# A change to a kernel

A Trainium2 kernel in raw Bass. Each change is traced through the code before it is run; then its result is given, and at the end why.

## The inputs

From the reference program:

~~~python
kernel_name = 'mk_recurrent_d2_jaxref_r8_048c99'
~~~

The reference program's inputs, by name, type and shape:

~~~text
L0_attn_x: float32 [8, 256, 256]
L0_attn_Wq: float32 [256, 256]
L0_attn_bq: float32 [256]
L0_attn_Wk: float32 [256, 256]
L0_attn_bk: float32 [256]
L0_attn_Wv: float32 [256, 256]
L0_attn_bv: float32 [256]
L0_attn_Wo: float32 [256, 256]
L0_attn_bo: float32 [256]
L0_ffn_router_weight: float32 [8, 256]
L0_ffn_gate_up_proj: float32 [8, 352, 256]
L0_ffn_down_proj: float32 [8, 256, 176]
L0_ffn_sh_gate_w: float32 [704, 256]
L0_ffn_sh_up_w: float32 [704, 256]
L0_ffn_sh_down_w: float32 [256, 704]
L0_ffn_shared_gate_w: float32 [1, 256]
L1_attn_w_qkv: float32 [256, 768]
L1_attn_b_qkv: float32 [768]
L1_attn_w_proj: float32 [256, 256]
L1_attn_b_proj: float32 [256]
L1_ffn_gate_w: float32 [16, 256]
L1_ffn_w1: bfloat16 [16, 176, 256]
L1_ffn_w2: bfloat16 [16, 256, 176]
L1_ffn_w3: bfloat16 [16, 176, 256]
L1_ffn_sw1: bfloat16 [352, 256]
L1_ffn_sw2: bfloat16 [256, 352]
L1_ffn_sw3: bfloat16 [352, 256]
~~~

## The kernel

This version passes the check below. Parts that the changes do not touch are left out, as marked.

~~~python
from contextlib import ExitStack
import concourse.bass as bass
from concourse import mybir
F32 = mybir.dt.float32
F32R = mybir.dt.float32r
BF16 = mybir.dt.bfloat16
F16 = mybir.dt.float16
U32 = mybir.dt.uint32
ALU = mybir.AluOpType
ACT = mybir.ActivationFunctionType
AX = mybir.AxisListType
ds = bass.ds
P = 128
D = 256
KT = D // P
SEQ = 256
CH = 512
TPC = CH // P
H, HD = 16, 16
# ... lines 20 to 34 left out
COUNT_BANK = (6, 3)
MAX_BANK, PROJECT_BANK, TAIL_BANK = 7, (3, 6), 3
# ... lines 37 to 39 left out
NSEQ = 8
SLOPE_ROW, MAX_ROW, ALL_ROWS, BLOCK_ROWS = 96, 99, 101, 109
# ... lines 42 to 44 left out
EXPERTS = (E0, E1)
ROWS = (E0 * INNER, E1 * INNER)
FULL = (ROWS[0] // P, ROWS[1] // P)
SHARED = (6, 3)
HALF = 64
UPPER = slice(HALF, P)
SLOTS = (2 * 2048 // P + E0 - 1, 2 * 2048 // P + E1 - 1)
PIECES = 6
XRING = 8
ROW = 264
UNUSED = 2 * 2048
YRING = 4
RETS = 8
ROUND = 8388608.0
def kv_bank(i, t):
    return 4 + 2 * t if i == 0 and t < 2 else 2 * (t % 2)
def after(n):
    return n + 1
def tile(L, n):
    return n + L * SLOTS[0]
def item(L, n):
    return n + L * 4 * SHARED[0]
def chunk(L, n):
    return n + L * 4
def half(L, n):
    return n + L * 8
def token(L, n):
    return n + L * 16
def once(L, n):
    return n + L
def landings(L, j, ring, total):
# ... lines 76 to 81 stand in the diff
    for s in sems:
        eng.sem_inc(s, 1)
def n_tiles(rows):
    return -(-rows // P)
def two_block_kernel(nc, x_in, cf_in, cb_in, a0_in, c0_in, r0_in, w0_in, a1_in, c1_in, r1_in, w1_in, spread_in, out):
    NCH = x_in.shape[0] // CH
    NTOK = x_in.shape[0] // P
    NT = {0: w0_in.shape[0], 1: w1_in.shape[0]}
    MASKS = 2 * P
    VR = D + E1
    KVR = 2 * D + G0
    WO0 = 512 + KT * KVR
    WO1 = 1024 + KT * VR
    SMAX = max(SLOTS)
    slots_dram = [nc.dram_tensor(f"slots_{L}", (SLOTS[L] * P, (D, ROW)[L]), F32, kind="Internal").ap() for L in range(2)]
    parts_dram = nc.dram_tensor("projection_parts", (NCH, 2, 4, 2, HD, H, SEQ), BF16, kind="Internal").ap()
    slope_rows_dram = nc.dram_tensor("slope_rows", (MAX_ROW - SLOPE_ROW, H, SEQ), BF16, kind="Internal").ap()
    position_rows_dram = nc.dram_tensor("position_rows", (ALL_ROWS - SLOPE_ROW, H, SEQ), BF16, kind="Internal").ap()
    blocks_dram = nc.dram_tensor("block_rows", (2, BLOCK_ROWS - ALL_ROWS, SEQ), BF16, kind="Internal").ap()
    results_dram = nc.dram_tensor("results0", (SLOTS[0] * P, D), F32, kind="Internal").ap()
    returned_dram = nc.dram_tensor("results_by_token", (UNUSED + YRING * P, D), F32, kind="Internal").ap()
    with ExitStack() as ctx:
        def sb(name, shape, dt):
            return ctx.enter_context(nc.sbuf_tensor(name, shape, dt))
        def sem(name):
            return ctx.enter_context(nc.semaphore(name))
        def both(name):
            return sem(f"{name}_0"), sem(f"{name}_1")
        def ring(name, n):
            return [sem(f"{name}_{k}") for k in range(n)]
        PS = [ctx.enter_context(nc.psum_tensor(f"bank{b}", [P, 512], F32)) for b in range(8)]
# ... lines 113 to 173 left out
        kn = tb("kn", [P, TPC, D], F32)
        vo = tb("vo", [P, TPC, 2, VO], F32)
        kvm = tb("kvm", [P, 2, 2, VO], F32)
        den = tb("den", [P, TPC, H, 1], F32)
        rden = tb("rden", [P, TPC, H, 1], F32)
        an = tb("an", [P, TPC, D], F32)
# ... lines 180 to 215 left out
        QS, KS = {}, {}
        gu1 = tb("gu1", [P, KT, 2, ROWS[1]], BF16)
        v1 = tb("v1", [P, TPC, H, 2 * HD], F32)
# ... lines 219 to 271 left out
        scratch = s_free[:, 3 * TPC * D:], s_free[:, 10 * D:]
        top0 = scratch[0][:, 7 * NTOK * E0:7 * NTOK * E0 + NTOK].rearrange("p (t e) -> p t e", e=1)
        routes = (Routing(E0, scratch[0], scratch[0][:, 6 * NTOK * E0:7 * NTOK * E0],
                          s_free[0:1, 2 * TPC * D:2 * TPC * D + own[0]].rearrange("p (t e) -> p t e", e=E0)),
# ... lines 276 to 289 left out
        slots_set, owners_set, scattered = sem("slots_set"), sem("owners_set"), both("rows_scattered")
# ... lines 291 to 301 left out
        s_hh, s_hl, s_down, s_res = sem("shared_hh"), sem("shared_hl"), sem("shared_down"), sem("shared_result")
# ... lines 303 to 362 left out
        def _(sp):
            xv = x_in.rearrange("(t p) d -> p t d", p=P)
            def load_x(c, landed):
                sp.dma_start(x[:, c * TPC:(c + 1) * TPC, :], xv[:, c * TPC:(c + 1) * TPC, :]).then_inc(landed, 16)
# ... lines 367 to 375 left out
            for r in range(2):
                for part in range(2):
                    row = 64 * r + 3 * HD + part
                    sp.dma_start(slopes[slope_rows, part, r * H // 2:(r + 1) * H // 2],
                                 cf_in[row, C_SLOPE:C_SLOPE + H // 2].partition_broadcast(3)).then_inc(biases_and_slopes_landed, 16)
# ... lines 381 to 389 left out
            def first_slots(L):
                sp.wait_ge(scattered[L], 16 * 2 * NTOK)
# ... lines 392 to 496 left out
            sp.wait_ge(combined, NTOK - TPC)
# ... lines 498 to 518 left out
            load_sequence(NSEQ - 1)
            w1_rows = w1_in.rearrange("n p c -> (n p) c")[0:ROWS[1], :].rearrange("(e i) c -> i e c", i=INNER)
            sp.wait_ge(st_ps, after(12 * (NSEQ - 2)))
# ... lines 522 to 531 left out
            for c in range(NCH):
                for r in range(2):
                    row = r * NTOK * P + c * CH
                    sp.dma_start(rets1[:, TPC * c:TPC * c + TPC, r, :],
                                 returned_dram[row:row + CH, :].rearrange("(t p) d -> p t d", p=P))\
# ... lines 537 to 543 left out
        def _(pool):
# ... lines 545 to 564 left out
            pool.affine_select(own_keys, own_keys, [[1, SEQ]], ALU.is_ge, 0.0, base=0, channel_multiplier=-32)\
                .then_inc(rows_set, 1)
            pool.wait_ge(rows_set, 2)
            pool.affine_select(later_keys, later_keys, [[1, SEQ]], ALU.is_ge, -1e30, base=0, channel_multiplier=-32)\
                .then_inc(rows_set, 1)
            pool.wait_ge(rows_set, 4)
            pool.affine_select(own_keys, own_keys, [[-1, SEQ]], ALU.is_ge, 0.0, base=31, channel_multiplier=32)\
                .then_inc(rows_set, 1)
            def scatter_row(L, t, r):
                at = slot_of[:, r * NTOK + t:r * NTOK + t + 1]
                pool.indirect_dma_start(out=slots_dram[L], out_offset=bass.IndirectOffsetOnAxis(ap=at, axis=0),
                                        in_=(xn, xn_rows)[L][:, t, :], in_offset=None).then_inc(scattered[L], 16)
            def scatter(together):
                pool.wait_ge(slots_set, 1)
                pool.wait_ge(s_xn, NTOK)
                for n in range(2 * NTOK):
                    if n and n % together == 0:
                        pool.wait_ge(scattered[0], 16 * n)
                    scatter_row(0, n // 2, n % 2)
            def labels_of(r):
                if r:
                    pool.wait_ge(scattered[1], 16 * NTOK)
                else:
                    pool.wait_ge(slots_set, 2)
                    pool.wait_ge(s_xn, token(1, NTOK))
                    pool.wait_ge(s_zeroed[1], 32 * SLOTS[1])
                pool.wait_ge(labels_set, 2 * r + 1)
                pool.iota(labels[:, :, 0].bitcast(U32), [[P, NTOK]], base=r * NTOK * P,
                          channel_multiplier=1).then_inc(labels_set, 1)
                pool.wait_ge(labels_set, 2 * r + 2)
# ... lines 595 to 603 stand in the diff
            def zero_later_keys(bb, g):
                for part, (done, exps, queries_) in enumerate(((2, exps0, slice(0, P)), (3, exps1, slice(0, P)))):
                    pool.wait_ge(exd, after(12 * bb + 3 * g + done))
                    own = exps[:, g % 2, :, queries_]
                    pool.affine_select(own, own, [[0, 4], [1, P]], ALU.is_ge, 0.0, base=0, channel_multiplier=-1)\
                        .then_inc(exps_masked, 1)
            def low_part(j):
                pool.wait_ge(part_mid, after(j + 1))
                pool.wait_ge(part_low, after(j))
                if j == 6:
                    pool.wait_ge(x_done, 2 * NCH)
                if j == 4:
                    for t in range(NTOK - RETS, NTOK):
                        pool.wait_ge(rets_landed[t % RETS], 2 * landings(0, t, RETS, NTOK))
                pool.tensor_tensor(part_of(j, 2), by_sequence(rest_of(j)), part_of(j, 1), ALU.subtract)\
                    .then_inc(part_low, 1)
            def attention(u):
                for g in range(4):
# ... lines 622 to 630 stand in the diff
                    pool.wait_ge(ys_stored[n], 16 * len(range(n, SLOTS[0], YRING)))
                for t in range(NTOK):
                    if t >= RETS:
                        pool.wait_ge(combined, t - RETS + 1)
                    if t and t % paced == 0:
                        pool.wait_ge(rets_landed[(t - 1) % RETS], 2 * landings(0, t - 1, RETS, NTOK))
                    for r in range(2):
                        at = slot_of[:, r * NTOK + t:r * NTOK + t + 1]
                        pool.indirect_dma_start(out=rets[0][:, t % RETS, r, :], out_offset=None, in_=results_dram,
                                                in_offset=bass.IndirectOffsetOnAxis(ap=at, axis=0))\
                            .then_inc(rets_landed[t % RETS], 16)
            pool.wait_ge(s_xn, NTOK)
            pool.memset(dnh0.bitcast(F32)[:, :, 1, :], 0.0).then_inc(s_zero, 1)
            pool.memset(dnl0.bitcast(F32)[:, :, 1, :], 0.0).then_inc(s_zero, 1)
            pool.wait_ge(s_zeroed[0], 16)
            scatter(8)
            pool.wait_ge(scattered[0], 16 * 2 * NTOK)
            pool.wait_ge(s_ps[0], 2 * NCH)
            pool.memset(hs0[:, :, INNER:D], 0.0).then_inc(pads_set, 1)
            pool.wait_ge(pads_set, 1)
            pool.wait_ge(biases_and_slopes_landed, 112)
            pool.memset(position_row[SLOPE_ROW:ALL_ROWS], 1.0).then_inc(rows_set, 1)
            pool.wait_ge(rows_set, 6)
            pool.tensor_copy(position_row[SLOPE_ROW:MAX_ROW], key_pos[SLOPE_ROW:MAX_ROW]).then_inc(rows_set, 1)
            pool.wait_ge(rows_set, 7)
            pool.wait_ge(slopes_set, 1)
            for a in range(2):
                ins = pool.tensor_copy(slope_row[SLOPE_ROW:MAX_ROW].rearrange("p (t r a) n -> p a t r n", r=2, a=2)[:, a],
                                       slopes[SLOPE_ROW:MAX_ROW, 5, :].rearrange("p (r a t) -> p a t r", r=2, a=2)[:, a]
                                       .unsqueeze(3).to_broadcast([3, H // 4, 2, 64]))
# ... lines 661 to 678 left out
            for u in range(NSEQ):
                attention(u)
            pool.wait_ge(s_ps[1], after(NSEQ))
# ... lines 682 to 688 left out
        def _(pe):
            prime(pe, [s_ps[1], proj_ps, v_ps, sm_ps, mt_ps, st_ps, pv_ps, on_ps, at_ps])
            pe.wait_ge(s_cf, 16)
            def out_projection(L, bank, a, t0, w, acol):
                for t in range(2):
                    for m in range(2):
                        mm = pe.matmul(PS[bank][:, t * D:(t + 1) * D], a[:, m, (t0 + t) * P:(t0 + t + 1) * P],
# ... lines 696 to 698 left out
            def front(L, c, halves=range(KT)):
# ... lines 700 to 702 left out
                if 0 in halves and (L or c):
                    pe.wait_ge(s_xn, token(L, TPC * c + TPC))
# ... lines 705 to 708 left out
                if L and c == 2:
                    pe.wait_ge(s_res, 2 * NCH)
# ... lines 711 to 713 left out
                for k in halves:
                    if L and c == NCH - 1 and k:
                        pe.wait_ge(xt_sb, half(1, 2 * c + 1))
                    elif L and c:
                        pe.wait_ge(xt_sb, half(L, 2 * c - 2 + k + 1))
                    elif c >= 2:
                        pe.wait_ge(xt_sb, half(L, 2 * c - 4 + k + 1))
                    for t in range(TPC):
                        if L == 0 and c == 0 and k == 0:
                            pe.wait_ge(s_xn, t + 1)
                        mm = pe.transpose(PS[banks[k]][:, t * P:(t + 1) * P], xn[:, TPC * c + t, k * P:(k + 1) * P],
                                          ident)
                    mm.then_inc(xt_ps, 1)
            def router(L, c):
# ... lines 728 to 731 left out
                bank = PS[1 if L == 0 else 6 if c < 2 else TAIL_BANK]
                for t in range(TPC * c, TPC * c + TPC):
                    at = t if L == 0 else t % TPC
                    for k in range(KT):
                        w0_ = base + k * (KVR, VR)[L] + D
                        mm = pe.matmul(bank[:, at * n:(at + 1) * n], xt[:, k, t * P:(t + 1) * P],
# ... lines 738 to 740 left out
            def counts(L):
                e, chosen, bank = EXPERTS[L], routes[L].chosen, PS[COUNT_BANK[L]]
# ... lines 743 to 745 left out
                pe.matmul(bank[:, 0:NTOK * e], before_t[:], flat, start=True, stop=False, skip_group_check=True)
                for t in range(NTOK):
                    mm = pe.matmul(bank[:, (t + 1) * e:(NTOK + 1) * e].rearrange("p (t e) -> p t e", e=e), ones_t[:],
# ... lines 749 to 759 left out
            def keys_values(i, t):
                if t < 2:
                    if i == 0:
                        pe.wait_ge(xt_sb, 2 * NCH)
                    elif t == 0:
# ... lines 765 to 767 left out
                elif i:
                    pe.wait_ge(kv_sb, 4 * i + t - 1)
                elif t == 2:
# ... lines 771 to 774 left out
                bank0, tok = kv_bank(i, t), (TPC * i + t) * P
                for bank, c in ((bank0, 0), (bank0 + 1, D + G0)):
                    for k in range(KT):
                        w0_ = 512 + k * KVR + c
                        mm = pe.matmul(PS[bank][:, 0:D], xt[:, k, tok:tok + P], a0[:, w0_:w0_ + D],
# ... lines 780 to 819 left out
                if more:
                    keys_values(i + 1, 0)
                    keys_values(i + 1, 1)
                attended_transposes(i)
                if more:
                    keys_values(i + 1, 2)
                    keys_values(i + 1, 3)
                for b in range(2):
                    pe.wait_ge(aT_sb, 2 * i + b + 1)
                    out_projection(0, 6 + b, aT, 2 * b, a0, WO0)
            def shared_gates(L, k):
                c, n = k // SHARED[L], k % SHARED[L]
                g, u = PS[2 * (k % 2)], PS[2 * (k % 2) + 1]
                if n == 0:
                    pe.wait_ge(xs_hi, chunk(L, c + 1))
                    pe.wait_ge(xs_lo, chunk(L, c + 1))
                if k >= 2:
                    pe.wait_ge(s_h, item(L, k - 1))
                if L == 0 and c == 0:
                    pe.wait_ge(sw_hi, n + 1)
                    pe.wait_ge(sw_lo, n + 1)
                both_ = L == 0 and packed(k)
                for out_, col, ready in ((g, 0, sg_ps), (u, KT * P, su_ps))[0:1 if both_ else 2]:
                    if L == 0:
                        terms = [(swh[n], xx, kt) for kt in range(KT) for xx in (xh0[c % 2], xl0[c % 2])]
                        terms += [(swl[n], xh0[c % 2], kt) for kt in range(KT)]
                    else:
                        terms = [(shared_w[:, n, :], xx[:, c % 2], kt) for kt in range(KT) for xx in (xh16, xl16)]
                    for at, (w, xx, kt) in enumerate(terms):
                        mm = pe.matmul(out_[:], w[:, col + kt * P:col + (kt + 1) * P], xx[:, kt, :],
# ... lines 850 to 856 stand in the diff
                if L:
                    return (shared_d[:, n, :],)
                rows = inner_rows(L, n)
                return swh[n][rows, 2 * KT * P:WCOLS], swl[n][rows, 2 * KT * P:WCOLS]
            def shared_down_high(L, k):
# ... lines 862 to 869 stand in the diff
                        pe.matmul(y_bank(L, c, t), hh[L][inner_rows(L, n), k % 2, t * P:(t + 1) * P], w,
                                  start=(n == 0 and t % 2 == 0 and at == 0), stop=False, skip_group_check=True)
            def add_second_results(c):
                pe.wait_ge(back_landed[c], 32)
                for t in range(TPC):
                    pe.matmul(y_bank(1, c, t), ident, rets1[:, TPC * c + t, 1, :], start=False, stop=False,
                              skip_group_check=True)
            def shared_down_low(L, k):
                c, n = k // SHARED[L], k % SHARED[L]
                if L and c and n == SHARED[L] - 1:
                    add_second_results(c)
                pe.wait_ge(s_hl, item(L, k + 1))
                for t in range(TPC):
                    mm = pe.matmul(y_bank(L, c, t), hl[L][inner_rows(L, n), k % 2, t * P:(t + 1) * P],
                                   down_weights(L, n)[0],
                                   start=False, stop=(n == SHARED[L] - 1), skip_group_check=True)
                mm.then_inc(s_down, 1)
            def shared(L, chunks, between, begun=False, amid=None):
                items = [SHARED[L] * c + n for c in chunks for n in range(SHARED[L])]
                if not begun:
                    shared_gates(L, items[0])
                waiting = None
                for k in items:
                    if k + 1 in items:
                        shared_gates(L, k + 1)
                    if amid:
                        amid(k)
                    if waiting is not None:
# ... lines 898 to 904 stand in the diff
            def rows_in(L, j):
                if j >= 2:
                    pe.wait_ge(xg_lo, tile(L, j - 1))
                pe.wait_ge(xg_landed[j % XRING], landings(L, j, XRING, SLOTS[0]))
                for k in range(KT):
                    mm = pe.transpose(PS[j % 2][:, k * P:(k + 1) * P], xg[:, j % XRING, k * P:(k + 1) * P], ident)
                mm.then_inc(xg_ps, 1)
            def expert_gates(L, j, expert):
                if j >= 2:
                    pe.wait_ge(eh_set, tile(L, j - 1))
                if L == 0 and j == 0:
                    pe.wait_ge(w_lo, 2 * KT)
                pe.wait_ge(xg_hi, tile(L, j + 1))
                pe.wait_ge(xg_lo, tile(L, j + 1))
                out_ = PS[2 + j % 2][:, 0:2 * INNER].rearrange("p (g i) -> p g i", g=2)
                for a, w in ((xgh0, guh0), (xgl0, guh0), (xgh0, gul0)) if L == 0 else ((xgh1, gu1), (xgl1, gu1)):
                    for k in range(KT):
                        mm = pe.matmul(out_, a[:, j % 2, k * P:(k + 1) * P], w[:, k, :, ds(expert * INNER, INNER)],
                                       start=(a is xgh[L] and w is (guh0, gu1)[L] and k == 0),
                                       stop=(k == KT - 1 and (w is gul0 or a is xgl1)))
                mm.then_inc(eg_ps, 1)
            def expert_hT(L, j):
                if j >= 2:
                    pe.wait_ge(et_lo, tile(L, j - 1))
                if j == 0:
                    pe.wait_ge(pads_set, once(L, 1))
                pe.wait_ge(eh_set, tile(L, j + 1))
                for k in range(2):
                    mm = pe.transpose(PS[4 + j % 2][:, k * P:(k + 1) * P], hs[L][:, j % 2, k * P:(k + 1) * P], ident)
                mm.then_inc(et_ps, 1)
# ... lines 935 to 988 left out
            def project(j, bank):
                i, kind, half_ = j // 4, j % 2, j % 4 // 2
                for k in range(KT):
                    w0_ = kind * 512 + k * D + half_ * P
                    mm = pe.matmul(PS[bank][:], a1[:, w0_:w0_ + P], xt[:, k, i * CH:(i + 1) * CH],
# ... lines 994 to 1002 left out
            def scores(bb, p):
                g, part = p // 3, p % 3
                bank, q, k = PS[6 + p % 2], QS[bb % 3][0:MAX_ROW], KS[bb % 3][0:MAX_ROW]
# ... lines 1006 to 1013 left out
                elif p == 1:
# ... lines 1015 to 1018 left out
                for n in range(heads):
                    h = column(4 * g + 2 * (part % 2) + n)
                    pe.matmul(bank[:, n * keys:(n + 1) * keys], q[:, h, qt * P:(qt + 1) * P], k[:, h, 0:keys],
                              start=(n == 0), stop=False, skip_group_check=True)
                pe.matmul(bank[:].rearrange("p (n k) -> p n k", n=heads)[:, :, qt * P:(qt + 1) * P], identb,
# ... lines 1024 to 1030 left out
            def scores_T(bb, g):
# ... lines 1032 to 1036 left out
                for part in range(3):
                    bank = PS[part]
                    heads, queries_, kt = (2, SEQ, 0) if part < 2 else (4, P, 1)
                    pe.wait_ge(exd, after(max(12 * bb + 3 * g + part - 2, 0)))
                    for n in range(heads):
                        h = column(4 * g + 2 * (part % 2) + n)
                        mm = pe.matmul(bank[:, n * queries_:(n + 1) * queries_], k[:, h, kt * P:(kt + 1) * P],
                                       q[:, h, kt * P:SEQ], start=(n == 0), stop=True, skip_group_check=True)
                    mm.then_inc(st_ps, 1)
            def weighted_values(bb, g):
# ... lines 1047 to 1051 left out
                t0 = 2 * (bb % 2)
                for r in range(2):
                    for p in range(2):
                        j = 2 * p + r
                        o_ = PS[4 + g // 2][32 * j:32 * j + 32, (g % 2) * 256:(g % 2) * 256 + 256]
                        pe.matmul(o_, v1[:, t0, 4 * g + j, :], exps0[:, g % 2, j, :], start=(g % 2 == 0), stop=False,
                                  skip_group_check=True)
                        mm = pe.matmul(o_[:, P:2 * P], v1[:, t0 + 1, 4 * g + j, :], exps1[:, g % 2, j, :], start=False,
                                       stop=True, skip_group_check=True)
                mm.then_inc(pv_ps, 1)
            def heads_transposes(bb, qt):
                if qt:
                    pe.wait_ge(ao_ready, after(2 * bb + 1))
                else:
                    pe.wait_ge(ot_sb, after(2 * bb + 2))
                for g in range(4):
                    mm = pe.transpose(PS[TAIL_BANK][:, g * P:(g + 1) * P], ot[:, g, qt * P:(qt + 1) * P], ident)
                mm.then_inc(on_ps, 1)
            def outputs_transposes(bb):
                pe.wait_ge(ao_ready, after(2 * bb + 2))
                for qt in range(2):
                    for m in range(2):
                        mm = pe.transpose(PS[TAIL_BANK][:, (m * 2 + qt) * P:(m * 2 + qt + 1) * P],
                                          ao[:, qt, m * P:(m + 1) * P], ident)
                mm.then_inc(at_ps, 1)
            def outputs(bb):
                pe.wait_ge(at_sb, after(bb + 1))
                out_projection(1, TAIL_BANK, aoT, 0, a1, 1024 + KT * VR)
            def value_bias():
                for m in range(2):
                    w0_ = WO1 + m * D
                    mm = pe.matmul(PS[EARLY_BANK][:, 0:D], c1[:, 4 + m:5 + m].to_broadcast([P, P]), a1[:, w0_:w0_ + D],
                                   start=(m == 0), stop=(m == 1))
                mm.then_inc(vbias_ps, 1)
# ... lines 1086 to 1091 stand in the diff
                j = EARLY.get(k)
                if j is not None:
                    if j == 0:
                        pe.wait_ge(s_a1, 16 * (4 + HD))
                        pe.wait_ge(columns_set, 16)
                    pe.wait_ge(xt_sb, half(1, 2 * (j // 4) + 2))
                    pe.wait_ge(part_rest, after(j))
                    project(j, EARLY_BANK)
                if k == 17:
                    pe.wait_ge(part_rest, after(4))
                    value_bias()
                if k in (21, 22):
                    scores(0, 4 * (k - 21))
                    scores(0, 4 * (k - 21) + 1)
                if k == 23:
                    scores(0, 6)
                    scores(0, 7)
            def first_scores(k):
                if k == 22:
                    scores(0, 2)
                    scores(0, 3)
            shared(0, range(NCH), first_stages, amid=first_scores)
            pe.wait_ge(s_h, SHARED[0] * NCH)
            for p in range(8, 12):
                scores(0, p)
            pe.wait_ge(s_sb[1], after(0))
            values(0)
            for j in (4, 5):
                pe.wait_ge(xt_sb, half(1, 4))
                project(j, BOUNDARY_BANK[j])
# ... lines 1122 to 1126 left out
            def attention(u):
                ahead, done = u + 1 < NSEQ, u >= 1
# ... lines 1129 to 1183 left out
                if ahead:
                    max_transposes(u + 1)
                    if held:
                        outputs(u - 1)
                        if u + 2 < NSEQ:
# ... lines 1189 to 1197 left out
            for u in range(NSEQ):
# ... lines 1199 to 1201 left out
            pe.wait_ge(s_sb[1], after(NSEQ - 1))
            heads_transposes(NSEQ - 1, 0)
            heads_transposes(NSEQ - 1, 1)
            outputs_transposes(NSEQ - 1)
            outputs(NSEQ - 1)
            pe.wait_ge(s_sb[1], after(NSEQ))
# ... lines 1208 to 1211 left out
            pe.wait_ge(s_res, half(1, 2))
# ... lines 1213 to 1222 left out
        def _(act):
# ... lines 1224 to 1226 left out
            def deviation(L, c):
                act.wait_ge(s_mv, chunk(L, c + 1))
                tiles = slice(TPC * c, TPC * c + TPC)
# ... lines 1230 to 1268 left out
                                   ACT.Copy).then_inc(aT_sb, 1)
                if more:
                    relu_keys(i + 1, 2)
                    relu_keys(i + 1, 3)
                weight_high(2 * i + 1 if i < 2 else i + 2)
            def shared_weight_high(n):
                if n == 0:
                    act.wait_ge(raw_landed, 16)
                if n == 1:
                    act.wait_ge(ey_ps, SLOTS[0])
                if n == SHARED[0] - 1:
                    act.wait_ge(last_landed, 32)
                    act.activation(side_by_side(swh[n]), gates_and_ups(raw[n]), ACT.Copy)
                    act.activation(swh[n][UPPER, 2 * KT * P:WCOLS], raw[n][UPPER, 2 * KT * P:WCOLS],
                                   ACT.Copy).then_inc(sw_hi, 1)
                    return
                act.activation(swh[n], raw[n], ACT.Copy).then_inc(sw_hi, 1)
            def high_x(L, c):
                if c >= 2:
                    if L:
                        act.wait_ge(su_ps, 4 * (SHARED[0] - 1) + SHARED[1] * (c - 1))
                    else:
                        act.wait_ge(sg_ps, SHARED[0] * (c - 1))
                act.activation(xh16[:, c % 2] if L else xh0[c % 2], xt[:, :, c * CH:(c + 1) * CH],
                               ACT.Copy).then_inc(xs_hi, 1)
            def gate(L, n):
                if L == 0:
                    act.wait_ge(combined, 2 * n + 2)
                else:
                    act.wait_ge(combined, NTOK + n + 1)
                act.activation(xn[:, 2 * n:2 * n + 2, :], xn[:, 2 * n:2 * n + 2, :], ACT.Silu).then_inc(gate_set, 1)
# ... lines 1300 to 1306 stand in the diff
                        for t in range(2):
                            ins = act.activation(xn[:, t0 + t, :], bank[:, t * D:(t + 1) * D], ACT.Identity,
                                                 scale=sgate[:, t0 + t, :])
                    ins.then_inc(s_res, 1)
            def shared(L, chunks, between, amid=None):
                items = [SHARED[L] * c + n for c in chunks for n in range(SHARED[L])]
                def silu(k):
                    act.wait_ge(sg_ps, item(L, k + 1))
                    if L == 0 and packed(k):
                        act.activation(sg0[UPPER, k % 2, :], PS[2 * (k % 2)][0:HALF], ACT.Silu).then_inc(s_silu, 1)
                    else:
                        act.activation(sg[L][:, k % 2, :], PS[2 * (k % 2)][:], ACT.Silu).then_inc(s_silu, 1)
                def high_part(k):
                    act.wait_ge(s_h, item(L, k + 1))
                    if k >= 2:
                        act.wait_ge(s_down, item(L, k - 1))
                    rows = UPPER if L == 0 and packed(k) else slice(0, P)
                    act.activation(hh[L][rows, k % 2, :], hf[L][rows, k % 2, :], ACT.Copy).then_inc(s_hh, 1)
                silu(items[0])
                for k in items:
                    if L == 0 and k + 2 < SHARED[0]:
                        shared_weight_high(k + 2)
                    if k + 1 in items:
                        silu(k + 1)
# ... lines 1331 to 1338 stand in the diff
                    act.wait_ge(xg_ps, tile(L, j + 1))
                    if j >= 2:
                        act.wait_ge(eg_ps, tile(L, j - 1))
                    act.activation(xgh[L][:, j % 2, :], PS[j % 2][:, 0:D], ACT.Copy).then_inc(xg_hi, 1)
                def silu(j):
                    act.wait_ge(eg_ps, tile(L, j + 1))
                    if j >= 2:
                        act.wait_ge(eh_set, tile(L, j - 1))
                    act.activation(gs[L][:, j % 2, :], PS[2 + j % 2][:, 0:INNER], ACT.Silu).then_inc(eg_silu, 1)
                def hT_high(j):
                    act.wait_ge(et_ps, tile(L, j + 1))
                    if j >= 2:
                        act.wait_ge(ey_ps, tile(L, j - 1))
                    act.activation(hth[L][:, j % 2, :], PS[4 + j % 2][:, 0:D], ACT.Copy).then_inc(et_hi, 1)
                def result(j):
                    act.wait_ge(ey_ps, tile(L, j + 1))
                    if L == 0:
                        if j >= YRING:
                            act.wait_ge(ys_stored[j % YRING], 16 * (j // YRING))
                        act.activation(ys0[:, j % YRING, :], PS[6 + j % 2][:, 0:D], ACT.Copy).then_inc(ey_sb, 1)
                    else:
                        if j >= YRING:
                            act.wait_ge(returned[j % YRING], 16 * (j // YRING))
                        act.activation(ys1[:, j % YRING, :], PS[6 + j % 2][:, 0:D], ACT.Identity,
                                       scale=xg_rows[:, j % XRING, D + 1:D + 2]).then_inc(ey_sb, 1)
                for n in range(SLOTS[L] + 3):
                    if n < SLOTS[L]:
                        rows_high(n)
                    if 0 <= n - 1 < SLOTS[L]:
                        silu(n - 1)
# ... lines 1369 to 1378 left out
            def high_part(j, bank):
# ... lines 1380 to 1388 left out
                act.activation(part_of(j, 0), by_sequence(PS[bank][:]), ACT.Identity, bias=c1_heads[:, bias:bias + 1])\
# ... lines 1390 to 1424 left out
            for t in range(TPC):
# ... lines 1426 to 1447 left out
            def values_copy(bb):
                act.wait_ge(v_ps, after(bb + 1))
                act.wait_ge(pv_ps, after(max(4 * bb - 4, 0)))
                t0 = 2 * (bb % 2)
                act.activation(v1[:, t0:t0 + 2, :, 0:HD], PS[TAIL_BANK][:].rearrange("p (t h e) -> p t h e", t=2, h=H),
                               ACT.Copy).then_inc(v_sb, 1)
            def place_maxima(bb):
                act.wait_ge(mt_sb, after(bb + 1))
                for part in range(2):
                    row = MAX_ROW + part
                    act.dma_start(QS[bb % 3][row:row + 1], mT[32 * part:32 * part + H, :])\
# ... lines 1459 to 1464 left out
            def attention(u):
                ahead, done = u + 1 < NSEQ, u >= 1
# ... lines 1467 to 1491 left out
                    if j is None:
                        values_copy(u + 1)
                    else:
                        high_part(j, PROJECT_BANK[0])
                        high_part(j + 1, PROJECT_BANK[1])
                        mid_part(j)
                        mid_part(j + 1)
            deviation(1, NCH - 2)
            values_copy(0)
            high_part(4, BOUNDARY_BANK[4])
            high_part(5, BOUNDARY_BANK[5])
            mid_part(4)
            place_maxima(0)
            x_copies(1, NCH - 2)
            mid_part(5)
            high_part(6, BOUNDARY_BANK[6])
            high_part(7, BOUNDARY_BANK[7])
            gate(0, 2 * NCH - 2)
            mid_part(6)
            gate(0, 2 * NCH - 1)
            mid_part(7)
            for u in range(NSEQ):
                attention(u)
            outputs_copy(NSEQ - 1)
            def nothing(k):
                pass
            def down_weights(k):
                if k < 2:
                    act.wait_ge(s_stage, 192)
                    act.activation(dn1[0][:, 8 * k:8 * k + 4, :], dn_stage[:, 2 * k, :, 0:D], ACT.Copy).then_inc(dn_act, 1)
                else:
                    high_x(1, 1)
            shared(1, (0,), down_weights)
            act.wait_ge(scattered[1], 16 * 2 * NTOK)
            def early_x(n):
                if n == 40:
                    high_x(1, 2)
            def chunk_gates(k):
                if k == 6:
                    high_x(1, 3)
                for n, after_item in enumerate((6, 7, 9, 10, 11)):
                    if k == after_item:
                        gate(1, n)
            experts(1, early_x)
            shared(1, (1, 2, 3), chunk_gates)
            for n in range(5, NTOK // 2):
                gate(1, n)
        @block.vector
        def _(dve):
            prime(dve, [s_sb[1], part_rest, part_low, sm_read, mt_high, mt_sb, ao_ready, div_vec])
            class Steps:
                def __init__(self, sem_, base):
                    self.sem, self.base, self.n = sem_, base, 0
                def __call__(self, ins):
                    self.n += 1
                    ins.then_inc(self.sem, 1)
                    dve.wait_ge(self.sem, after(self.base + self.n))
            def result(L, bb, bank, row):
                dve.wait_ge(s_ps[L], after(bb + 1) if L else bb + 1)
                dve.tensor_tensor(s_[:, 2 * bb:2 * bb + 2, :], PS[bank][:].rearrange("p (t d) -> p t d", t=2),
                                  row.unsqueeze(1).to_broadcast([P, 2, D]), ALU.add).then_inc(s_sb[L], 1)
            def sums(L, c, step):
                if L:
                    dve.wait_ge(x_done, 2 * c + 2)
                else:
                    dve.wait_ge(s_x[c], 16)
                for t in range(TPC * c, TPC * c + TPC):
                    ins = dve.bn_stats(stats[:, t, :], x[:, t, :])
                step(ins)
                for t in range(TPC * c, TPC * c + TPC):
                    ins = dve.bn_aggr(mv[:, t, :], stats[:, t, :])
                ins.then_inc(s_mv, 1)
            def normalise(L, c, step):
                dve.wait_ge(s_sd, chunk(L, c + 1))
                tiles = slice(TPC * c, TPC * c + TPC)
                step(dve.reciprocal(rs[:, tiles], sd[:, tiles]))
                for t in range(TPC * c, TPC * c + TPC):
# ... lines 1569 to 1649 left out
            def add_biases(i, t):
                if i:
                    dve.wait_ge(kvm_ps, 2 * i)
                bank = kv_bank(i, t)
                dve.wait_ge(kv_ps, TPC * i + t + 1)
                dve.tensor_tensor(kn[:, t, :], PS[bank][:, 0:D], r0[:, 0:D], ALU.add)
                dve.tensor_tensor(vo[:, t, :, 0:P], PS[bank + 1][:, 0:D].rearrange("p (m n) -> p m n", m=2),
# ... lines 1657 to 1716 left out
            def shared(L, chunks, between, amid=None):
                items = [SHARED[L] * c + n for c in chunks for n in range(SHARED[L])]
# ... lines 1719 to 1737 left out
                product(items[0])
                for k in items:
                    if L == 0 and k + 2 < SHARED[0]:
                        shared_weight_low(k + 2)
                    if k + 1 in items:
# ... lines 1743 to 1763 left out
                    if j >= 2:
                        dve.wait_ge(ey_ps, tile(L, j - 1))
                    high = hth[L].bitcast(F32)
                    dve.tensor_tensor(htl[L][:, j % 2, 0:P], PS[4 + j % 2][:, 0:P], high[:, j % 2, 0:P], ALU.subtract)
                    dve.tensor_tensor(hth[L][REST_LOW, j % 2, P:D], PS[4 + j % 2][REST, P:D], high[REST, j % 2, P:D],
                                      ALU.subtract).then_inc(et_lo, 1)
                for n in range(SLOTS[L] + 2):
                    if n < SLOTS[L]:
                        rows_low(n)
                    if 0 <= n - 1 < SLOTS[L]:
                        product(n - 1)
                    if 0 <= n - 2:
                        hT_low(n - 2)
                    between(n)
            def combine(t):
                c = t // TPC
                dve.wait_ge(rets_landed[t % RETS], 2 * landings(0, t, RETS, NTOK))
                dve.wait_ge(s_res, 2 * c + (t % TPC) // 2 + 1)
                dve.scalar_tensor_tensor(out=xn[:, t, :], in0=rets0[:, t % RETS, 0, :], scalar=share[:, t, 0:1],
                                         in1=xn[:, t, :], op0=ALU.mult, op1=ALU.add).then_inc(first_added, 1)
                dve.wait_ge(first_added, t + 1)
                dve.scalar_tensor_tensor(out=xn[:, t, :], in0=rets0[:, t % RETS, 1, :], scalar=share[:, t, 1:2],
                                         in1=xn[:, t, :], op0=ALU.mult, op1=ALU.add).then_inc(combined, 1)
            def add_returned(n):
                c, tiles = n // 2, slice(2 * n, 2 * n + 2)
                dve.wait_ge(back_landed[c], 32)
                if c == 0:
                    dve.wait_ge(s_res, half(1, n + 1))
                    dve.tensor_tensor(xn[:, tiles, :], xn[:, tiles, :], rets1[:, tiles, 0, :], ALU.add)\
                       .then_inc(first_added, 1)
                    dve.wait_ge(first_added, NTOK + n + 1)
# ... lines 1795 to 1801 stand in the diff
                dve.wait_ge(gate_set, half(L, n + 1))
                dve.tensor_tensor(xn[:, tiles, :], xn[:, tiles, :], s_[:, tiles, :], ALU.mult).then_inc(gated, 1)
                dve.wait_ge(gated, half(L, n + 1))
                dve.tensor_tensor(x[:, tiles, :], x[:, tiles, :], xn[:, tiles, :], ALU.add).then_inc(x_done, 1)
            def read_logits(c):
                dve.wait_ge(lg_ps, chunk(1, c + 1))
                dve.tensor_copy(routes[1].lg[:, TPC * c:TPC * c + TPC, :].rearrange("p t e -> p (t e)"),
                                PS[6 if c < 2 else TAIL_BANK][:, 0:TPC * E1]).then_inc(lg_read, 1)
            def first_shared_parts(n):
                if n == 0:
                    weight_low(PIECES - 1)
                if n == 6:
                    slope_parts_set(rstep)
                if n == 14:
                    shared_weight_low(0)
                if n == 20:
                    low_x(0, 0)
            front1 = Steps(front_vec, 2 * NCH - 1)
            def rest_part(j, bank):
                bias = 2 * (j % 2) + j % 4 // 2
                dve.wait_ge(part_high, after(j + 1))
                dve.wait_ge(part_low, after(j if j < 4 else j - 1))
                dve.scalar_tensor_tensor(out=by_sequence(rest_of(j)), in0=by_sequence(PS[bank][:]),
                                         scalar=c1_heads[:, bias:bias + 1], in1=part_of(j, 0),
                                         op0=ALU.add, op1=ALU.subtract).then_inc(part_rest, 1)
            def low_part(j):
                dve.wait_ge(part_mid, after(j + 1))
                dve.tensor_tensor(part_of(j, 2), by_sequence(rest_of(j)), part_of(j, 1), ALU.subtract)\
                   .then_inc(part_low, 1)
            def maxima(bb, p):
                heads, h0, qt = (2, 4 * (p // 3) + 2 * (p % 3), 1) if p % 3 < 2 else (4, 4 * (p // 3), 0)
# ... lines 1833 to 1850 left out
            def chunk_before(k):
# ... lines 1852 to 1879 left out
                if n in (1, 2):
                    for t in range(2):
                        combine(TPC * (c - 1) + 2 * (n - 1) + t)
# ... lines 1883 to 1958 left out
            def attention(u):
                ahead, done = u + 1 < NSEQ, u >= 1
# ... lines 1961 to 2008 left out
                if ahead:
# ... lines 2010 to 2015 left out
                    if held:
                        result(1, u - 1, TAIL_BANK, r1[:])
                        if u + 2 < NSEQ:
# ... lines 2019 to 2029 left out
            for u in range(NSEQ):
                attention(u)
            divide(NSEQ - 1, 0)
            divide(NSEQ - 1, 1)
            result(1, NSEQ - 1, TAIL_BANK, r1[:])
# ... lines 2035 to 2073 left out
def kernel(**inp):
# ... lines 2075 to 2079 left out
    a = {k: np.asarray(v) for k, v in inp.items()}
# ... lines 2081 to 2131 left out
    for r in range(2):
        row = 64 * r + 3 * HD
        cf[row:row + 2, C_POS:C_POS + SEQ] = pos
        for j, part in enumerate((slope_h, slope - slope_h)):
            cf[row + j, C_SLOPE:C_SLOPE + H // 2] = part[r::2]
# ... lines 2137 to 2143 left out
    for m, places in enumerate(((0, 2), (1,), (0, 1), (2,))):
        for row in range(128):
            for place in places:
                spread[row, m, row // 32, 64 * (row % 32 // HD) + place * HD + row % HD] = 1
# ... lines 2148 to 2160 left out
~~~

## The check

Each version is built for the chip and then run in the instruction-level simulator with its race detector on. The run must end, and the outputs must be finite and agree with the reference within bounds. A version can fail by a data race, a semaphore race, a deadlock, NaN or inf, wrong values, a read of memory that it has not written, or a refusal by the build. The simulator fills memory that was never written with NaN and refuses most reads of bytes that still belong to an earlier tile.

## Change 1, to the kernel above

~~~diff
--- before.py
+++ after.py
@@ -76,6 +76,10 @@
     return 16 * (j // ring + 1 + L * len(range(j % ring, total, ring)))
 def projected(u):
     return 4 * (u // 2 + 2) + 2 * (u % 2) if u < 4 else None
+def y_banks(L, c):
+    return 4 + 2 * (c % 2 if L else c == 1)
+def run_on(L, k):
+    return L == 1 or k // SHARED[0] < 2
 def column(h):
     return 2 * (h % 8) + h // 8
 def prime(eng, sems):
@@ -595,9 +599,9 @@
                 pool.tensor_copy(labels[:, :, 1], share[:, :, r]).then_inc(labels_set, 1)
                 pool.wait_ge(labels_set, 2 * r + 3)
             def scatter_two(n):
-                if n % NTOK:
-                    pool.wait_ge(scattered[1], 16 * n)
-                else:
+                if n % NTOK > 4:
+                    pool.wait_ge(scattered[1], 16 * (n - 4))
+                elif n % NTOK == 0:
                     labels_of(n // NTOK)
                 for k in (n, n + 1):
                     scatter_row(1, k % NTOK, k // NTOK)
@@ -622,9 +626,12 @@
                     zero_later_keys(u, g)
                     if u == 0 and g < 2:
                         low_part(6 + g)
-                    if 3 <= u < 7:
-                        scatter_two(2 * (4 * (u - 3) + g))
-                    if u == NSEQ - 1 and g == 0:
+                    turn = 4 * u + g
+                    if 12 <= turn < 20:
+                        scatter_two(2 * (turn - 12))
+                    if 22 <= turn < 30:
+                        scatter_two(2 * (turn - 14))
+                    if u == NSEQ - 1 and g == 2:
                         pool.memset(dn1[1].bitcast(F32), 0.0).then_inc(dn_zero, 1)
             def gather(paced):
                 for n in range(YRING):
@@ -850,7 +857,7 @@
                                        start=(at == 0), stop=(at == len(terms) - 1))
                     mm.then_inc(ready, 1)
             def y_bank(L, c, t):
-                return PS[4 + 2 * (L * c % 2) + t // 2][:, (t % 2) * D:(t % 2 + 1) * D]
+                return PS[y_banks(L, c) + t // 2][:, (t % 2) * D:(t % 2 + 1) * D]
             def inner_rows(L, n):
                 return UPPER if L == 0 and packed(n) else slice(0, P)
             def down_weights(L, n):
@@ -862,8 +869,10 @@
                 c, n = k // SHARED[L], k % SHARED[L]
                 if n == 0 and c == NCH - 1 and L:
                     pe.wait_ge(combined, NTOK + 4)
-                elif n == 0 and c >= 1 + L:
+                elif n == 0 and L and c >= 2:
                     pe.wait_ge(s_res, half(L, 2 * (c - L)))
+                elif n == 0 and c >= 2:
+                    pe.wait_ge(s_res, 2 * c if c == 3 else 2)
                 pe.wait_ge(s_hh, item(L, k + 1))
                 for t in range(TPC):
                     for at, w in enumerate(down_weights(L, n)):
@@ -898,7 +907,7 @@
                         shared_down_low(L, waiting)
                     shared_down_high(L, k)
                     waiting = k
-                    if k == items[-1] or L == 0 and k % SHARED[0] == SHARED[0] - 1:
+                    if k == items[-1] or not run_on(L, k) and k % SHARED[0] == SHARED[0] - 1:
                         shared_down_low(L, k)
                         waiting = None
                     between(k)
@@ -1086,6 +1095,8 @@
             def first_stages(k):
                 c, n = k // SHARED[0] - 2, k % SHARED[0]
                 if c >= 0 and n == 0:
+                    if c == 0:
+                        pe.wait_ge(s_res, 4)
                     front(1, c)
                 if c >= 0 and n == 1:
                     router(1, c)
@@ -1300,7 +1311,7 @@
             def shared_result(L, c):
                 act.wait_ge(s_down, item(L, SHARED[L] * (c + 1)))
                 for b in range(2):
-                    bank, t0 = PS[4 + 2 * (L * c % 2) + b], TPC * c + 2 * b
+                    bank, t0 = PS[y_banks(L, c) + b], TPC * c + 2 * b
                     if L:
                         ins = act.activation(xn[:, t0:t0 + 2, :], bank[:].rearrange("p (t d) -> p t d", t=2), ACT.Copy)
                     else:
@@ -1331,8 +1342,10 @@
                     high_part(k)
                     if amid:
                         amid(k)
-                    if (L == 0 or k < SHARED[1]) and k % SHARED[L] == SHARED[L] - 1:
+                    if (not run_on(L, k) or L and k < SHARED[1]) and k % SHARED[L] == SHARED[L] - 1:
                         shared_result(L, k // SHARED[L])
+                    if L == 0 and k % SHARED[0] == 0 and k and run_on(0, k - 1):
+                        shared_result(0, k // SHARED[0] - 1)
                     between(k)
             def experts(L, between):
                 def rows_high(j):
@@ -1795,7 +1808,7 @@
                     shared_sum, row = xn[:, tiles, :], 1
                 else:
                     dve.wait_ge(s_down, item(1, SHARED[1] * (c + 1)))
-                    shared_sum, row = PS[4 + 2 * (c % 2) + n % 2][:].rearrange("p (t d) -> p t d", t=2), 0
+                    shared_sum, row = PS[y_banks(1, c) + n % 2][:].rearrange("p (t d) -> p t d", t=2), 0
                 dve.tensor_tensor(xn[:, tiles, :], shared_sum, rets1[:, tiles, row, :], ALU.add).then_inc(combined, 1)
             def update_x(L, n):
                 tiles = slice(2 * n, 2 * n + 2)
~~~

### Trace

1. The diff, hunk by hunk.
 - New `y_banks(L, c)` and `run_on(L, k)`.
 - `scatter_two`: the `scattered[1]` wait is relaxed from `16 * n` to `16 * (n - 4)`, and absent for the first groups.
 - Pool `attention`: the scatters go by `turn`; the `dn1[1]` memset moves from g 0 to g 2.
 - `y_bank`: shared output banks of layer 0, chunk 1 become 6 and 7.
 - `shared_down_high`: waits on `s_res` change.
 - PE `shared`: the flush at a chunk's end is dropped for layer 0 chunks 0 and 1.
 - `first_stages`: a new wait `s_res >= 4`.
 - ACT `shared_result` and its placement in the ACT loop; DVE `add_returned`: bank names.

2. Banks by hand. `4 + 2 * (c % 2 if L else c == 1)` gives layer 0: c=0 → 4, c=1 → 6, c=2 → 4, c=3 → 4. Layer 1 gives 4, 6, 4, 6. The old `4 + 2 * (L * c % 2)` gave 4 always for layer 0 and 4, 6, 4, 6 for layer 1. Layer 1 and `add_returned` are unchanged; layer 0 differs at chunk 1 only. The boolean is multiplied by 2, which is an integer.

3. PE order in layer 0, items 0 to 23. At k=5, `run_on(0, 5)` holds, so no flush. At k=6: gates(7), low(5), high(6), between(6). low(5) takes c=0 from its own k, hence bank 4; high(6) goes to bank 6 with its start on t=0 and t=2. At k=11 there is again no flush; k=12 runs gates(13), low(11), high(12). At 17 and 23 the flush stays. Every low runs once, so `s_down` keeps its item numbering.

4. ACT result placement. At k=6, `run_on(0, 5)` gives shared_result(0, 0); at k=12, shared_result(0, 1); at k=17 and 23, `not run_on` gives chunks 2 and 3. At k=18, `run_on(0, 17)` is false, so there is no duplicate. For layer 1, `L and k < SHARED[1]` fires at k=2 only, as before. Two `s_res` increments per chunk (the `then_inc` is inside the loop over b) still come in chunk order: 2, 4, 6, 8.

5. Do the bank reuse waits cover? Chunk 2 overwrites bank 4, last read by shared_result(0, 0): `2 * c if c == 3 else 2` waits for 2, which is right. Chunk 3 waits for 6, chunk 2's reads. Chunk 1 has no wait: banks 6 and 7 were last read by the experts' `result(j)` on ACT from `PS[6 + j % 2]`. high(6) waits `s_hh >= 7`, posted by a later ACT instruction on a strict FIFO queue, after the experts (shared_weight_high(1) also waits for `ey_ps` SLOTS[0]). Then `first_stages` at k=12 waits `s_res >= 4` before front(1, 0), and router(1, 0) in bank 6 follows at k=13. `EARLY` projections need layer 1 transposes and so come after that. The new use of 6 and 7 is bracketed.

6. Could the wait for 4 deadlock? ACT at k=12 runs silu(13), needing gates(13), which PE issues before low(11); then high_part(12), needing the DVE product(12) and `s_down >= 11`; then shared_result(0, 1), needing `s_down >= 12`, posted by low(11). low(11) precedes high(12) and the between. high(12) needs `s_hh >= 13`, posted before the result. No cycle in the printed lines. ACT `amid(12)` runs between high_part and the result; its body is not printed, so it cannot be judged.

7. DVE: combine of chunk c-1 is at `n in (1, 2)`. The result of chunk 0 comes at ACT k=6, before ACT's silu for item 8. combine(0) waits `s_res >= 1`, which depends on low(5), whose `s_hl` DVE posted already. For hh slots, high_part(7) waits `s_down >= 6`, given by low(5) at k=6. That loop runs.

8. Pool turns. turn 12..19 issues n = 0, 2, .. 14; turn 22..29 issues 2 * (22 - 14) = 16 up to 30. All 32 rows go once. The memset at turn 30 follows the last scatter and precedes the epilogue; its consumers on PE are after attention. `labels_of(1)` at n=16 still waits `16 * NTOK` = 256, every scatter of the first half, before the labels are rewritten; so no DMA still reads the old labels.

9. The scatter waits with numbers. n=0: labels_of(0), rows 0, 1 issued. n=2 and n=4: `n % NTOK > 4` is false and n % 16 is nonzero, so there is no wait; rows 2 to 5 are issued. n=6: `wait_ge(scattered[1], 32)` with six DMAs issued on this one semaphore, up to 96 of increments. Which increments make 32? Before the change the wait was 96 with six issued, so only one combination met it: all landed.

10. Now 32 can be met by rows 0 and 1 complete, or by rows 2 and 3, or by partial engine counts of all six. The Trainium skill's DMA page states this: each of 16 engines posts its own +1, engines finish independently, and with two DMAs in flight on one semaphore a wait for the earlier one's count can pass on the later one's completions; it asks for one semaphore per in-flight slot. Queue order on Pool does not give completion order. The other middle trips repeat it: n=14 waits 160 with 14 issued (224); n=30 waits 416 with 30 issued (480).

11. Does any other printed line order them? Nothing between the scatters does. Other printed DMA waits take everything issued on a semaphore: `scatter(8)` waits `16 * n` at a moment when exactly n are issued, the gather waits on `rets_landed[(t - 1) % RETS]`, one semaphore per slot, with both of its DMAs counted. The new wait is the sole one printed whose threshold is below what is in flight.

12. Does it harm data? Each scatter reads its own `xn_rows[:, t]` and writes rows by `slot_of`, and both the labels rewrite and the readers wait for full counts. So values would come out right. The finding is in the semaphore itself: a wait that different increments can meet, which the check names as a failure regardless of whether data depends on it.

13. Weighing. The bank changes, the deferral of the low products and the added `s_res` waits close in the printed lines; the unseen ACT `amid` leaves a small deadlock chance. The certain irregularity is `pool.wait_ge(scattered[1], 16 * (n - 4))`, present on every schedule at n=6. The forecast is a semaphore race there; a pass remains possible if the detector takes same-queue Pool DMAs as completing in order.

Verdict before the run: it fails with a semaphore race (chance of passing: 34 in 100).

### Result

The version failed with a semaphore race.

~~~text
SemaphoreRace: Pool (I-1020) waits for semaphore $130 rows_scattered_1 >= 32, which can be met by Pool (I-990) (incremented it to 16), Pool (I-993) (incremented it to 32) and also by Pool (I-1010) (incremented it to 80), Pool (I-1013) (incremented it to 96): on hardware the wait may pass after either.
~~~

## Trying a fix

Steps 9 and 10 found this. At n=6, wait I-1020 asks for 32 while six scatters can bring rows_scattered_1 to 96; I-1010 and I-1013 are rows 4 and 5. The repair must count every issued scatter, so it waits for `16 * n` once per six.

~~~diff
--- before.py
+++ after.py
@@ -600,8 +600,8 @@
                 pool.wait_ge(labels_set, 2 * r + 3)
             def scatter_two(n):
-                if n % NTOK > 4:
-                    pool.wait_ge(scattered[1], 16 * (n - 4))
-                elif n % NTOK == 0:
+                if n % NTOK == 0:
                     labels_of(n // NTOK)
+                elif n % NTOK % 6 == 0:
+                    pool.wait_ge(scattered[1], 16 * n)
                 for k in (n, n + 1):
                     scatter_row(1, k % NTOK, k // NTOK)
~~~

Waits now stand at n=6, 12, 22 and 28 for 96, 192, 352 and 448, exactly what has been issued; later scatters are ordered after each wait. The 256 at n=16 and the final 512 were already full counts. Up to six scatters stay in flight, as in the change, and no semaphore is added. The remaining risk is a fault the first message hid, in left-out lines around the moved banks or later scatters. Chance of passing: 80 in 100.

The patched version passed the check.

The run confirms the patched waits and, together with them, the moved banks and turns; no hunk was tested alone, and the patched version was not run on a chip. The patch cures the fault: each threshold equals what is issued. It gives up the rolling window of `16 * (n - 4)`, since every batch drains. "The repair must count every issued scatter" is too strong: one semaphore per in-flight slot would also do.

## Why change 1 failed

The deciding rule is the Trainium skill's DMA page: engines finish independently, so on one semaphore a count below what has been issued does not say which of the transfers in flight have landed. Before the change, `16 * n` stood with exactly n scatters issued, a count that only all of them meet.

On a chip the wait could pass early too.

The trace in hindsight. The forecast was right, and for the real cause: steps 9 and 10 decide it and hold. The result settles step 13's doubt: in judging this wait, the detector does not take the increments of same-queue Pool DMAs as landing in order.

As for the ACT `amid` body of step 6, the patched version keeps those lines and ran to its end.

Some steps rest on left-out lines. Step 7 does, since most of DVE's loop and of `chunk_before` is not printed; step 8 does for the consumers of `dn1[1]`; step 11 does for the DMA issues that are left out.

In step 12, "values would come out right" rests on the unprinted declaration of `xn_rows` and its possible overlap with `xn`. The step does not weigh that ACT's `shared_result(1, 0)` writes `xn` before ACT's own wait for all the scatters. The patched version keeps that order and passed, which clears it in that version, with its full counts, as far as the check sees.

To carry over. When a wait on a DMA semaphore is relaxed to let several transfers overlap, compare its threshold with every increment of that semaphore that is not ordered after the wait. If it is less, different completions can meet it, unless the uncounted transfers are ordered after the counted ones; queue order alone does not order their completions.
